# A change to a kernel

A Trainium2 kernel in raw Bass. Each change is traced through the code before it is run; then its result is given, and at the end why.

## The inputs

The reference program's inputs, by name, type and shape:

~~~text
dense_ctx: float32 [1024, 16]
ids: int32 [1024, 32]
tbl_0: float32 [1250, 64]
tbl_1: float32 [12500, 64]
tbl_2: float32 [12500, 64]
tbl_3: float32 [1250, 64]
tbl_4: float32 [125000, 64]
tbl_5: float32 [1250, 64]
tbl_6: float32 [1000, 64]
tbl_7: float32 [12500, 64]
tbl_8: float32 [12500, 64]
tbl_9: float32 [1250, 64]
tbl_10: float32 [12500, 64]
tbl_11: float32 [1250, 64]
tbl_12: float32 [125000, 64]
tbl_13: float32 [125000, 64]
tbl_14: float32 [1000, 64]
tbl_15: float32 [1000, 64]
tbl_16: float32 [12500, 64]
tbl_17: float32 [1000, 64]
tbl_18: float32 [12500, 64]
tbl_19: float32 [1000, 64]
tbl_20: float32 [12500, 64]
tbl_21: float32 [1000, 64]
tbl_22: float32 [1250, 64]
tbl_23: float32 [1000, 64]
tbl_24: float32 [1250, 64]
tbl_25: float32 [1250, 64]
tbl_26: float32 [1000, 64]
tbl_27: float32 [1000, 64]
tbl_28: float32 [1250, 64]
tbl_29: float32 [1000, 64]
tbl_30: float32 [1000, 64]
tbl_31: float32 [1000, 64]
W_top1: float32 [512, 512]
b_top1: float32 [512]
W_top2: float32 [512, 256]
b_top2: float32 [256]
W_top3: float32 [256, 1]
L0_rec_kernel: float32 [64, 496, 64]
~~~

## The kernel

This version passes the check below.

~~~python
import numpy as np
import concourse.bass as bass
from concourse import mybir
from contextlib import ExitStack
BATCH, FIELDS, EMBED, DENSE = 1024, 32, 64, 16
PAIRS = FIELDS * (FIELDS - 1) // 2
HID1, HID2 = 512, 256
P = 128
TILES = FIELDS // 2
SIZE = 256
BLOCKS = BATCH // SIZE
SUBS = SIZE // P
K_ORDER = []
for tile in range(TILES):
    K_ORDER += [((tile, s), (tile, s + 1)) for s in range(0, tile - 1, 2)]
    if tile % 4 == 3:
        K_ORDER.append(((tile - 2, tile - 3), (tile, tile - 1)))
    if tile % 8 == 7:
        K_ORDER.append((tile, None))
NK = len(K_ORDER)
WIDE = (6, 7, 8, 9, 10, 11, 12, 13)
IN_PASSES = [((tile, 0), (tile, 1)) for tile in range(2, TILES)] + [((tile, 2), (tile, 3)) for tile in WIDE]
DOUBLES = [double for double in K_ORDER if double not in IN_PASSES]
ND = len(DOUBLES)
QUADS = ND // 2
SLOTS = 16
ZGROUPS, ZROWS = 2, 4
PASSES = [(tile,) if tile in WIDE else (tile, tile + 1) for tile in range(2, TILES) if tile in WIDE or tile % 2 == 0]
NP = len(PASSES) * SUBS
SUMS = 16
SIDE_ROWS = 2 * (QUADS - SLOTS)
assert NK == 62 and ND == 40 and QUADS == 20 and NP == 22 and len(WIDE) == 8 and 2 * SIDE_ROWS + 16 == 32
def k_of(d):
    return K_ORDER.index(DOUBLES[d])
def self_tile(tile, bank, half, side):
    return tile - 7 + 4 * side + 2 * bank + half
def z_row(d, bank, half, side):
    q, first = divmod(d, 2)
    column_tile = 32 * (2 * first + bank)
    return (side, column_tile + 2 * q + half) if q < SLOTS else (2, column_tile + SIDE_ROWS * side + 2 * (q - SLOTS) + half)
def pass_row(tile, bank, field):
    return 16 * (tile // 2 - 1) + 8 * bank + 4 * (tile % 2) + field
def wide_row(tile, bank, field):
    column_tile, half = divmod(WIDE.index(tile), 2)
    return 32 * column_tile + 2 * SIDE_ROWS + 8 * half + 4 * bank + field - 4
NW = len(WIDE) * SUBS
def tile_of(d):
    return DOUBLES[d][0] if DOUBLES[d][1] is None else DOUBLES[d][1][0]
def pass_of(j):
    return PASSES[j // SUBS], j % SUBS
def by_scalar(j):
    return pass_of(j)[0][0] in WIDE
def wide_passes(k):
    return k // NP * NW + sum(by_scalar(j) for j in range(k % NP))
URING, PRING, CRING, RING, LANES = 3, 8, 3, 5, 8
BURST = 4
RATE = (5, 7)
def quads_behind(n):
    return range(max(0, n // 2 - 3), n // 2 - 1) if n % BURST == BURST - 1 else range(0)
LOOKED_UP = BLOCKS * TILES
SMALL, CHUNKS = 1000, 8
PART = SMALL // CHUNKS
SPLIT = ((0, 112), (112, PART))
FIELD_AT = list(range(FIELDS))
for here, there in ((4, 14), (5, 15), (7, 17), (8, 19), (9, 21)):
    FIELD_AT[here], FIELD_AT[there] = there, here
FRONT = (2, 3, 0, 1, 4)
BY_PRODUCT = tuple(m for m, tile in enumerate(FRONT) if tile >= 2)
PRODUCTS, FIRST_SMALL = len(BY_PRODUCT), 4
def tile_at(m):
    b, tile = divmod(m, TILES)
    return b, FRONT[tile] if b == 0 and tile < len(FRONT) else tile
IN_Z_PS = BY_PRODUCT[1:]
def copied_first(m):
    return max([n + 1 for n in range(m) if (n in IN_Z_PS) == (m in IN_Z_PS)], default=0) if m < len(FRONT) else m
def rows_needed(b, tile):
    return b * TILES + max(FRONT.index(t) if b == 0 and t in FRONT else t for t in range(tile + 1)) + 1
def lane_count(m):
    return 32 * SUBS * (m // LANES + (m % LANES not in BY_PRODUCT))
IN_TURN = [m for m in range(LOOKED_UP) if tile_at(m)[1] >= 4 and m not in BY_PRODUCT]
def tiles_in_front(m):
    place = IN_TURN.index(m) if m in IN_TURN else 0
    return max(0, m - LANES + 1, IN_TURN[place - RING] + 1 if place >= RING else 0)
AHEAD = 30
def pieces_in_front(m):
    return max(0, (4 * m - AHEAD) * (ND + NP) // (4 * TILES))
K_FIRST = [min(d for d, double in enumerate(K_ORDER) if (double[1] or double)[0] == tile) for tile in range(2, TILES)] + [NK]
K_AFTER_TILE = [max(0, tile - 3) for tile in range(2, TILES)]
START, GATHER, LANDING = 3.2, 1.25, 2.35
PIECE, QUAD, TURN, TRANSPOSE, COPY, FOLD, FILL, PRODUCT, COMPARE = 0.87, 0.87, 0.17, 0.33, 0.55, 0.5, 0.23, 3.5, 4.8
class Plan:
    def __init__(self):
        self.order, self.before, self.behind, self.quads, self.sums, self.folded = [], [], [], [], [], []
        self.fill = [0] * LOOKED_UP
        self.now, self.copied, self.issued, self.there, self.done, self.here = 5.6, 0, START, [], [], []
        self.open, self.passes, self.summed, self.folds, self.doubles, self.through, self.marks = [], 0, [], 0, 0, [0], [(0, 0, 0)]
        while self.doubles < BLOCKS * ND:
            self.step()
        while self.open:
            self.add_sums(SUMS, 0)
        if self.folds < BLOCKS:
            self.folded[-1] = self.folds
            self.folds += 1
    def landed(self, m):
        while len(self.there) <= m:
            n = len(self.there)
            if n in BY_PRODUCT:
                self.there.append(6.0 + COMPARE * (tile_at(n)[1] - 1) - PRODUCT)
                continue
            self.issued = max(self.issued, self.done[tiles_in_front(n) - 1] if tiles_in_front(n) else 0, self.through[pieces_in_front(n)]) + 2 * SUBS * GATHER
            self.there.append(self.issued - GATHER + LANDING)
        return self.there[m]
    def count(self):
        m = len(self.done)
        return 2 if m >= TILES and m % 2 == 0 else 1
    def next_there(self):
        return self.landed(len(self.done) + self.count() - 1)
    def left(self):
        n = self.doubles
        while n < BLOCKS * ND and rows_needed(n // ND, tile_of(n % ND)) <= len(self.done):
            n += 1
        return n - self.doubles
    def pass_there(self):
        b, j = divmod(self.passes, NP)
        return b < BLOCKS and len(self.open) < CRING and rows_needed(b, pass_of(j)[0][-1]) <= len(self.done)
    def transpose(self, into):
        m, count = len(self.done), self.count()
        if self.next_there() > self.now:
            if m < len(FRONT) and m not in BY_PRODUCT:
                self.fill[m] = int(0.8 * (self.next_there() - self.now) / FILL)
            self.now = self.next_there()
        into.append((m, count))
        if m in BY_PRODUCT:
            self.now = max(self.now + PRODUCT, 6.0 + COMPARE * (tile_at(m)[1] - 1))
        else:
            self.now += TURN + TRANSPOSE * count
        self.done += [self.now] * count
        self.copied = self.now + COPY
    def step(self):
        left, more = self.left(), len(self.done) < LOOKED_UP
        if more and (left == 0 or left == 1 and len(self.done) < TILES):
            if self.next_there() > self.now and self.pass_there():
                self.add_pass()
                return
            self.transpose(self.here)
            if left == 0:
                if self.left() and self.pass_there():
                    self.add_pass()
                if len(self.done) < TILES or not self.left():
                    return
        self.add_double()
    def append(self, what):
        self.order.append(what)
        self.before.append(self.here)
        self.here = []
        self.behind.append([])
        self.quads.append(range(0))
        self.sums.append([])
        self.folded.append(None)
        self.now += PIECE
        self.through.append(self.now + PIECE)
        self.mark()
        self.add_sums(RATE[len(self.open) == CRING or self.doubles >= (BLOCKS - 1) * ND], 2)
    def mark(self, quads=0):
        self.marks.append((self.now, len(self.order), quads or self.marks[-1][2]))
    def in_front(self, m, part):
        first, last = (next(mark[0] for mark in self.marks if mark[1] == n * (ND + NP)) for n in (1, BLOCKS))
        due = first + (last - first) / (4 * (LOOKED_UP - TILES)) * (4 * (m - TILES) - AHEAD + part)
        return max(mark for mark in self.marks if mark[0] <= max(0, due))
    def add_double(self):
        n = self.doubles
        b, d = divmod(n, ND)
        if self.left() and rows_needed(b, tile_of(d)) == len(self.done):
            self.now = max(self.now, self.copied)
        self.append((b, d, None))
        self.doubles += 1
        if n % BURST == BURST - 1:
            if self.pass_there():
                self.add_pass()
            if self.pass_there() and len(self.open) < 2:
                self.add_pass()
            if len(self.done) < LOOKED_UP and self.next_there() <= self.now - 1.5:
                self.transpose(self.behind[-1])
            self.quads[-1] = quads_behind(n)
            self.now += TURN
            for quad in self.quads[-1]:
                self.now += QUAD
                self.mark(quad + 1)
            self.now += TURN
            if self.summed and len(self.order) > self.summed[0] + 3:
                self.summed.pop(0)
                self.folded[-1] = self.folds
                self.folds += 1
                self.now += FOLD
    def add_pass(self):
        b, j = divmod(self.passes, NP)
        self.append((b, None, j))
        if by_scalar(j):
            self.open.append([len(self.order) - 1, b, j, 0])
        elif j == NP - 1:
            self.summed.append(len(self.order))
        self.passes += 1
    def add_sums(self, count, distance):
        while count > 0 and self.open and self.open[0][0] <= len(self.order) - 1 - distance:
            n, b, j, first = self.open[0]
            end = min(SUMS, first + count)
            count -= end - first
            self.sums[-1].append((b, j, first, end))
            self.open[0][3] = end
            if end == SUMS:
                self.open.pop(0)
PLAN = Plan()
AT = {what: n for n, what in enumerate(PLAN.order)}
PIECES = len(PLAN.order)
SELFS = [(b, d) for b, d, _ in PLAN.order if d is not None and DOUBLES[d][1] is None]
BACK_AT = AT[0, None, PASSES.index(WIDE[0:1]) * SUBS] - 3
assert PIECES == len(AT) == BLOCKS * (ND + NP) and PLAN.folds == BLOCKS
def tower(nc, ids, first_ids, tables, kern, dense, w1, b1, w2, b2, w3, out):
    f32, f32r, u32 = mybir.dt.float32, mybir.dt.float32r, mybir.dt.uint32
    ALU, ACT = mybir.AluOpType, mybir.ActivationFunctionType
    with ExitStack() as ctx:
        def sb(name, shape, dt=f32):
            return ctx.enter_context(nc.sbuf_tensor(name, shape, dt))
        def pb(name, shape):
            return ctx.enter_context(nc.psum_tensor(name, shape, f32))
        def sem(name):
            return ctx.enter_context(nc.semaphore(name))
        k_sb = sb("k_sb", [P, NK, 2, P])
        rows = sb("rows", [P, TILES, BATCH])
        nat = sb("nat", [P, RING, SUBS, P])
        nat03 = sb("nat03", [P, 2, SUBS, 4, P])
        prod = sb("prod", [P, PRING, 2, 2, SIZE])
        with nc.sbuf_tensor("id_row", [1, 2 * SIZE * PRODUCTS], f32r) as id_row, nc.sbuf_tensor("one_row", [1, PART], f32r) as one_row:
            pass
        pass_prod = sb("pass_prod", [P, CRING, 2, 2, SIZE])
        z_nat = sb("z_nat", [P, 2, SUBS, P])
        z_wide = sb("z_wide", [P, SUBS, P])
        zT = sb("zT", [P, ZROWS, BATCH])
        by_self = sb("by_self", [P, 2, 2, SIZE])
        w3_sb = sb("w3_sb", [P, HID2 // P])
        b1_sb = sb("b1_sb", [P, HID1 // P])
        b2_sb = sb("b2_sb", [P, HID2 // P])
        ids_sb = sb("ids_sb", [P, BATCH // P * FIELDS], u32)
        ident = sb("ident", [P, P])
        sel = sb("sel", [P, 62])
        w1_sb, w2_sb = rows[:, :, 0:P], rows[:, 0:HID1 * HID2 // P // P, P:2 * P]
        def cols_of(b):
            return slice(b * SIZE, (b + 1) * SIZE)
        k_flat = k_sb.rearrange("p d s n -> p (d s n)")
        small = [rows[0:PART, n, 2 * SIZE:] for n in range(4)]
        ones = [rows[0:PART, 4 + n, 2 * SIZE:] for n in range(12)] + [zT[0:PART, n, 2 * SIZE:] for n in range(4)]
        for t in range(2, PRODUCTS):
            spare = k_flat[0:PART, (NK - 20 * (t - 1)) * 2 * P:(NK - 20 * (t - 2)) * 2 * P].rearrange("p (x n) -> p x n", n=2 * SIZE)
            small += [spare[:, CHUNKS + h] for h in range(2)]
            ones += [spare[:, c] for c in range(CHUNKS)]
        small = [table.rearrange("p (c n) -> p c n", c=CHUNKS) for table in small]
        one_line = prod.rearrange("p r b s n -> p (r b s n)")[0:1]
        y_sb, row_number = prod[:, PRING - 1, 1, 1], nat03[:, 1, SUBS - 1, 3, 0:CHUNKS]
        small_ids = one_line[:, 0:2 * SIZE * PRODUCTS].bitcast(u32)
        id_numbers = prod.rearrange("p r b s n -> p (r b s n)")[0:PART, 20 * SIZE:20 * SIZE + 2 * SIZE * PRODUCTS].rearrange("p (t n) -> p t n", t=PRODUCTS)
        one_line = one_line[:, 8 * SIZE:8 * SIZE + PART]
        def h1T(g, cols):
            return k_flat[:, g * BATCH + cols.start:g * BATCH + cols.stop]
        def h2T(g, cols):
            return k_flat[:, (4 + g) * BATCH + cols.start:(4 + g) * BATCH + cols.stop]
        u_ps = pb("u_ps", [P, URING, 2, 2, SIZE])
        t_ps = pb("t_ps", [P, 2, SUBS, P])
        z_ps = pb("z_ps", [P, 2, SIZE])
        id_ps = [u_ps[0:PART, URING - 1, n].rearrange("p h n -> p (h n)") for n in range(2)]
        u_flat = u_ps.rearrange("p r h s n -> p (r h) (s n)")
        def h_ps(n):
            return u_flat[:, n % 6, :]
        ids_in, ident_zero, ident_ready = sem("ids_in"), sem("ident_zero"), sem("ident_ready")
        row_number_ready, ones_ready = sem("row_number_ready"), sem("ones_ready")
        small_ids_in, small_table_in = sem("small_ids_in"), [sem(f"small_table_in{t}") for t in range(PRODUCTS)]
        one_line_ready, one_row_ready, ids_copied, id_row_ready, ids_spread = sem("one_line_ready"), sem("one_row_ready"), sem("ids_copied"), sem("id_row_ready"), sem("ids_spread")
        sel_zero, sel_ready = sem("sel_zero"), sem("sel_ready")
        gathered = [sem(f"gathered{s}") for s in range(LANES)]
        transposed, rows_ready, by_self_in = sem("transposed"), sem("rows_ready"), sem("by_self_in")
        k_in = [sem(f"k_in{n}") for n in range(TILES)]
        u_ready, prod_ready, summed, z_out = sem("u_ready"), sem("prod_ready"), sem("summed"), sem("z_out")
        turned_back, nat_ready, wide_zero, pass_reduced = sem("turned_back"), sem("nat_ready"), sem("wide_zero"), sem("pass_reduced")
        z_zero, pass_summed, z_transposed, zT_out = sem("z_zero"), sem("pass_summed"), sem("z_transposed"), sem("zT_out")
        dense_in = [sem(f"dense_in{b}") for b in range(BLOCKS)]
        w1_in, w2_in, small_in = sem("w1_in"), sem("w2_in"), sem("small_in")
        h1_ps_ready, h1_ready, h2_ps_ready, h2_ready = sem("h1_ps_ready"), sem("h1_ready"), sem("h2_ps_ready"), sem("h2_ready")
        y_ps_ready, y_ready, stored = sem("y_ps_ready"), sem("y_ready"), sem("stored")
        def nat_of(m, s):
            b, tile = tile_at(m)
            return nat03[:, b % 2, s, tile, :] if tile < 4 else nat[:, IN_TURN.index(m) % RING, s, :]
        block_done = [max(AT[b, ND - 1, None], AT[b, None, NP - 1]) + 1 for b in range(BLOCKS)]
        block = ctx.enter_context(nc.Block())
        @block.gpsimd
        def _(pool):
            nc.gpsimd.memset(ident[:], 0.0).then_inc(ident_zero, 1)
            pool.wait_ge(ident_zero, 1)
            nc.gpsimd.affine_select(out=ident[:], in_=ident[:], compare_op=ALU.not_equal, fill=1.0, base=0,
                                    pattern=[[-1, P]], channel_multiplier=1).then_inc(ident_ready, 1)
            nc.gpsimd.iota(row_number[:], [[1, CHUNKS]], base=0, channel_multiplier=CHUNKS,
                           allow_small_or_imprecise_dtypes=True).then_inc(row_number_ready, 1)
            pool.wait_ge(ids_in, 16)
            for m in range(LOOKED_UP):
                if m in BY_PRODUCT:
                    continue
                b, tile = tile_at(m)
                if tiles_in_front(m):
                    pool.wait_ge(transposed, tiles_in_front(m))
                if tile == 0 and b >= 2:
                    pool.wait_ge(prod_ready, AT[b - 2, None, NP - 1] + 1)
                for n in range(SUBS):
                    for h in range(2):
                        _, pieces, quads = PLAN.in_front(m, 2 * n + h)
                        if pieces:
                            pool.wait_ge(u_ready, pieces)
                        if quads:
                            pool.wait_ge(summed, quads)
                        f = 2 * tile + h
                        col = (b * SUBS + n) * FIELDS + f
                        pool.indirect_dma_start(
                            nat_of(m, n)[:, h * EMBED:(h + 1) * EMBED], None, tables[f],
                            bass.IndirectOffsetOnAxis(ids_sb[:, col:col + 1], 0)).then_inc(gathered[m % LANES], 16)
            for m in range(LOOKED_UP - LANES, LOOKED_UP):
                pool.wait_ge(gathered[m % LANES], lane_count(m))
        @block.sync
        def _(sp):
            sp.dma_start(ids_sb[:], ids).then_inc(ids_in, 16)
            sp.dma_start(small_ids, first_ids).then_inc(small_ids_in, 16)
            def small_load(t):
                for h in range(2):
                    table = tables[FIRST_SMALL + 2 * t + h].rearrange("(p c) n -> p c n", c=CHUNKS)
                    for first, end in SPLIT:
                        sp.dma_start(small[2 * t + h][first:end], table[first:end]).then_inc(small_table_in[t], 16)
            for t in range(PRODUCTS):
                small_load(t)
            def by_self_load(n):
                b, d = SELFS[n]
                tile = DOUBLES[d][0]
                sp.wait_ge(rows_ready, b * TILES + tile + 1)
                if n > 0:
                    sp.wait_ge(prod_ready, AT[SELFS[n - 1] + (None,)] + 1)
                for bank in range(2):
                    for half in range(2):
                        t = self_tile(tile, bank, half, 0)
                        sp.dma_start(by_self[EMBED * half:EMBED * (half + 1), :, bank, :],
                                     rows[EMBED * (1 - bank):EMBED * (2 - bank), t:t + 5:4, cols_of(b)]).then_inc(by_self_in, 16)
            def dense_load(b):
                sp.dma_start(z_nat[:, b % 2, :, P - DENSE:P], dense[:, b * SUBS:(b + 1) * SUBS, :]).then_inc(dense_in[b], 16)
            for n, (first, end) in enumerate(zip(K_FIRST, K_FIRST[1:])):
                if K_AFTER_TILE[n] == 8:
                    by_self_load(0)
                if n == 0:
                    sp.wait_ge(gathered[FRONT.index(0)], lane_count(FRONT.index(0)))
                if K_AFTER_TILE[n]:
                    sp.wait_ge(transposed, K_AFTER_TILE[n])
                sp.dma_start(k_sb[:, first:end], kern[:, first:end]).then_inc(k_in[n + 2], 16)
            sp.dma_start(w3_sb[:], w3).then_inc(small_in, 16)
            sp.dma_start(b1_sb[:], b1).then_inc(small_in, 16)
            sp.dma_start(b2_sb[:], b2).then_inc(small_in, 16)
            sp.wait_ge(z_zero, 1)
            dense_load(0)
            dense_load(1)
            by_self_load(1)
            sp.wait_ge(prod_ready, block_done[0])
            sp.dma_start(w1_sb, w1).then_inc(w1_in, 16)
            sp.dma_start(w2_sb, w2).then_inc(w2_in, 16)
            for b in range(1, BLOCKS):
                by_self_load(2 * b)
                if b + 1 < BLOCKS:
                    sp.wait_ge(z_transposed, b)
                    dense_load(b + 1)
                by_self_load(2 * b + 1)
            sp.wait_ge(y_ready, 1)
            sp.dma_start(out.rearrange("o (k n) -> (o k) n", k=4), y_sb[0:P:32, :]).then_inc(stored, 16)
            sp.wait_ge(stored, 16)
        @block.scalar
        def _(act):
            def rows_out(m, count):
                b, tile = tile_at(m)
                act.wait_ge(transposed, m + count)
                if m in IN_Z_PS:
                    nc.scalar.activation(rows[:, tile, cols_of(b)], z_ps[:, 0], ACT.Copy).then_inc(rows_ready, 1)
                else:
                    nc.scalar.activation(rows[:, tile:tile + count, cols_of(b)],
                                         t_ps[:, 0:count].rearrange("p t n c -> p t (n c)"), ACT.Copy).then_inc(rows_ready, count)
            def add_along(b, j, first, end):
                tiles, s = pass_of(j)
                if first == 0:
                    act.wait_ge(prod_ready, AT[b, None, j] + 1)
                    if b > 0 and tiles == WIDE[0:1] and s == 0:
                        act.wait_ge(summed, b * QUADS)
                for x in range(first, end):
                    bank, t, field = x // 8, x // 4 % 2, x % 4
                    of = pass_prod[:, (b * NP + j) % CRING, bank, t, field * EMBED:(field + 1) * EMBED]
                    if t == 1:
                        row = wide_row(tiles[0], bank, 4 + field)
                        to = z_wide[:, s, row:row + 1]
                    else:
                        row = pass_row(tiles[0], bank, field)
                        to = z_nat[:, b % 2, s, row:row + 1]
                    op = nc.scalar.activation(of, of, ACT.Copy, accum_out=to)
                if end == SUMS:
                    op.then_inc(pass_summed, 1)
            def z_evacuate(b, g):
                act.wait_ge(summed, b * QUADS + min(QUADS, (g + 1) * SLOTS))
                if g == 0:
                    nc.scalar.activation(zT[:, 0:2, cols_of(b)], z_ps[:], ACT.Copy).then_inc(z_out, 1)
                else:
                    nc.scalar.activation(zT[:, 2, cols_of(b)], z_ps[:, 0, :], ACT.Copy).then_inc(z_out, 1)
            def zT_evacuate(b):
                act.wait_ge(z_transposed, b + 1)
                nc.scalar.activation(zT[:, ZROWS - 1, cols_of(b)], t_ps[:, 0].rearrange("p n c -> p (n c)"), ACT.Copy).then_inc(zT_out, 1)
            act.wait_ge(ident_ready, 1)
            nc.scalar.activation(y_sb[:, 0:1], ident[:, 0:1], ACT.Copy)
            for t in range(PRODUCTS):
                act.wait_ge(ids_spread, t + 1)
                nc.scalar.activation(id_numbers[:, t], id_ps[t % 2], ACT.Copy).then_inc(ids_copied, 1)
            for n, (b, d, j) in enumerate(PLAN.order):
                for m, count in PLAN.before[n]:
                    if m == len(FRONT):
                        act.wait_ge(z_zero, 1)
                        act.wait_ge(wide_zero, 1)
                    rows_out(m, count)
                for which in PLAN.sums[n]:
                    add_along(*which)
                for m, count in PLAN.behind[n]:
                    rows_out(m, count)
                if n == BACK_AT:
                    act.wait_ge(turned_back, 1)
                    nc.scalar.activation(nat03[:, 0, :, 2:4, :].rearrange("p s t c -> p t s c"), t_ps[:], ACT.Copy).then_inc(nat_ready, 1)
                for q in PLAN.quads[n]:
                    if q % QUADS in (SLOTS - 1, QUADS - 1):
                        z_evacuate(q // QUADS, q % QUADS // SLOTS)
                if PLAN.folded[n] is not None:
                    zT_evacuate(PLAN.folded[n])
            z_evacuate(BLOCKS - 1, ZGROUPS - 1)
            act.wait_ge(small_in, 48)
            def h1_out(n):
                m, cols = n % 4, slice(n // 4 * 512, (n // 4 + 1) * 512)
                act.wait_ge(h1_ps_ready, n + 1)
                nc.scalar.activation(h1T(m, cols), h_ps(n), ACT.Relu, bias=b1_sb[:, m:m + 1]).then_inc(h1_ready, 1)
            for n in range(8):
                h1_out(n)
            for n in range(4):
                m, cols = n % 2, slice(n // 2 * 512, (n // 2 + 1) * 512)
                act.wait_ge(h2_ps_ready, n + 1)
                nc.scalar.activation(h2T(m, cols), h_ps(8 + n), ACT.Relu, bias=b2_sb[:, m:m + 1]).then_inc(h2_ready, 1)
            act.wait_ge(y_ps_ready, 1)
            nc.scalar.activation(y_sb[0:97, :], h_ps(12)[0:97, 0:(BATCH // 4)], ACT.Copy).then_inc(y_ready, 1)
        @block.vector
        def _(dve):
            nc.vector.memset(one_line, 1.0).then_inc(one_line_ready, 1)
            nc.vector.memset(sel[:], 0.0).then_inc(sel_zero, 1)
            nc.vector.memset(z_nat[:], 0.0).then_inc(z_zero, 1)
            nc.vector.memset(z_wide[:], 0.0).then_inc(wide_zero, 1)
            dve.wait_ge(one_line_ready, 1)
            nc.vector.tensor_copy(one_row[:], one_line).then_inc(one_row_ready, 1)
            dve.wait_ge(sel_zero, 1)
            nc.vector.memset(sel[0:EMBED, 30:31], 1.0).then_inc(sel_ready, 1)
            nc.vector.memset(sel[EMBED:P, 31:32], 1.0).then_inc(sel_ready, 1)
            dve.wait_ge(small_ids_in, 16)
            for t in range(PRODUCTS):
                part = slice(2 * SIZE * t, 2 * SIZE * (t + 1))
                nc.vector.tensor_copy(id_row[:, part], small_ids[:, part]).then_inc(id_row_ready, 1)
            dve.wait_ge(row_number_ready, 1)
            for n in range(PRODUCTS * CHUNKS):
                t, c = divmod(n, CHUNKS)
                dve.wait_ge(ids_copied, t + 1)
                for h in range(2):
                    half = slice(SIZE * h, SIZE * (h + 1))
                    nc.vector.tensor_scalar(ones[n][:, half], id_numbers[:, t, half], row_number[0:PART, c:c + 1], None, ALU.is_equal).then_inc(ones_ready, 1)
            def multiply_double(n, b, d):
                u, a = u_ps[:, n % URING], b * ND + d
                to = prod[:, a % PRING]
                dve.wait_ge(u_ready, n + 1)
                if a >= PRING:
                    dve.wait_ge(summed, (a - PRING) // 2 + 1)
                one, two = DOUBLES[d]
                if two is not None:
                    by = rows[:, one[1]:two[1] + 1:two[1] - one[1], cols_of(b)]
                    nc.vector.tensor_tensor(to, u, by.unsqueeze(1).to_broadcast([P, 2, 2, SIZE]), ALU.mult).then_inc(prod_ready, 1)
                else:
                    dve.wait_ge(by_self_in, 64 * (SELFS.index((b, d)) + 1))
                    nc.vector.tensor_tensor(to, u, by_self.rearrange("p s b n -> p b s n"), ALU.mult).then_inc(prod_ready, 1)
            def multiply_pass(n, b, j):
                u, k = u_ps[:, n % URING], b * NP + j
                dve.wait_ge(u_ready, n + 1)
                if k >= CRING and by_scalar((k - CRING) % NP):
                    dve.wait_ge(pass_summed, wide_passes(k - CRING + 1))
                tiles, s = pass_of(j)
                if tiles[0] in WIDE:
                    if b == 0:
                        dve.wait_ge(nat_ready, 1)
                    by = nat03[:, b % 2, s].rearrange("p (x t) n -> p x (t n)", x=2).unsqueeze(1)
                else:
                    by = nat03[:, b % 2, s, 0:2].rearrange("p t n -> p (t n)").unsqueeze(1).unsqueeze(1)
                nc.vector.tensor_tensor(pass_prod[:, k % CRING], u, by.to_broadcast([P, 2, 2, SIZE]), ALU.mult).then_inc(prod_ready, 1)
                if not by_scalar(j):
                    row = pass_row(tiles[0], 0, 0)
                    if b >= 2:
                        dve.wait_ge(z_transposed, b - 1)
                    dve.wait_ge(prod_ready, n + 1)
                    nc.vector.tensor_reduce(z_nat[:, b % 2, s, row:row + SUMS], pass_prod[:, k % CRING].rearrange("p h t (f n) -> p (h t f) n", f=4),
                                            mybir.AxisListType.X, ALU.add).then_inc(pass_reduced, 1)
            for n, (b, d, j) in enumerate(PLAN.order):
                if d is not None:
                    multiply_double(n, b, d)
                else:
                    multiply_pass(n, b, j)
        @block.tensor
        def _(pe):
            def fill(n, count):
                if count and n >= URING:
                    pe.wait_ge(prod_ready, n - URING + 1)
                for _ in range(count):
                    nc.tensor.matmul(u_ps[:, n % URING, 0, 0, 0:P], ident[:], ident[:], start=True, stop=True)
            def transpose(m, count, folds, turned):
                for t in range(m, m + count):
                    pe.wait_ge(gathered[t % LANES], lane_count(t))
                pe.wait_ge(rows_ready, copied_first(m))
                if folds:
                    pe.wait_ge(zT_out, folds)
                if turned:
                    pe.wait_ge(nat_ready, 1)
                for t in range(count):
                    for s in range(SUBS):
                        op = nc.tensor.transpose(t_ps[:, t, s, :], nat_of(m + t, s), ident[:])
                op.then_inc(transposed, count)
            def turn_back(tiles):
                pe.wait_ge(rows_ready, tiles)
                for t in range(2):
                    for s in range(SUBS):
                        op = nc.tensor.transpose(t_ps[:, t, s, :], rows[:, 2 + t, s * P:(s + 1) * P], ident[:])
                op.then_inc(turned_back, 1)
            def spread_ids(t):
                pe.wait_ge(id_row_ready, t + 1)
                if t >= 2:
                    pe.wait_ge(ids_copied, t - 1)
                nc.tensor.matmul(id_ps[t % 2], one_row[:], id_row[:, 2 * SIZE * t:2 * SIZE * (t + 1)], start=True, stop=True).then_inc(ids_spread, 1)
            def look_up(m):
                t = tile_at(m)[1] - 2
                place = z_ps[:, 0] if m in IN_Z_PS else t_ps[:, 0].rearrange("p s n -> p (s n)")
                pe.wait_ge(small_table_in[t], 16 * len(SPLIT) * 2)
                if copied_first(m):
                    pe.wait_ge(rows_ready, copied_first(m))
                for c in range(CHUNKS):
                    for h in range(2):
                        pe.wait_ge(ones_ready, 2 * (t * CHUNKS + c) + h + 1)
                        op = nc.tensor.matmul(place[EMBED * h:EMBED * (h + 1)], small[2 * t + h][:, c],
                                              ones[t * CHUNKS + c][:, SIZE * h:SIZE * (h + 1)], start=c == 0, stop=c == CHUNKS - 1)
                op.then_inc(transposed, 1)
            def fold(b, tiles):
                pe.wait_ge(pass_summed, (b + 1) * NW)
                pe.wait_ge(pass_reduced, (b + 1) * (NP - NW))
                pe.wait_ge(dense_in[b], 16)
                pe.wait_ge(rows_ready, tiles)
                if b > 0:
                    pe.wait_ge(zT_out, b)
                for s in range(SUBS):
                    op = nc.tensor.transpose(t_ps[:, 0, s, :], z_nat[:, b % 2, s, :], ident[:])
                op.then_inc(z_transposed, 1)
            def interact(n, b, d):
                if n >= URING:
                    pe.wait_ge(prod_ready, n - URING + 1)
                pe.wait_ge(rows_ready, rows_needed(b, tile_of(d)))
                for side in range(2):
                    u = u_ps[:, n % URING, :, side, :]
                    if DOUBLES[d][1] is not None:
                        tile = DOUBLES[d][side][0]
                        for h in range(2):
                            part = slice(EMBED * h, EMBED * (h + 1))
                            op = nc.tensor.matmul(u[:, h, :], k_sb[part, k_of(d), side, :], rows[part, tile, cols_of(b)], start=True, stop=True)
                    else:
                        for turn in range(2):
                            for h in range(2):
                                half = turn ^ h
                                tile = self_tile(DOUBLES[d][0], h, half, side)
                                part, into = slice(EMBED * h, EMBED * (h + 1)), slice(EMBED * half, EMBED * (half + 1))
                                op = nc.tensor.matmul(u[into, h, :], k_sb[part, k_of(d), side, into],
                                                      rows[part, tile, cols_of(b)], start=True, stop=True)
                op.then_inc(u_ready, 1)
            def interact_pass(n, b, j):
                tiles, s = pass_of(j)
                at = b * SIZE + s * P
                if n >= URING:
                    pe.wait_ge(prod_ready, n - URING + 1)
                pe.wait_ge(rows_ready, rows_needed(b, tiles[-1]))
                for t, tile in enumerate(tiles):
                    k = K_ORDER.index(((tile, 0), (tile, 1)))
                    for h in range(2):
                        part = slice(EMBED * h, EMBED * (h + 1))
                        if tile in WIDE:
                            op = nc.tensor.matmul(u_ps[:, n % URING, h].rearrange("p x n -> p (x n)"), rows[part, tile, at:at + P],
                                                  k_sb[part, k:k + 2].rearrange("p d s n -> p (d s n)"), start=True, stop=True)
                        else:
                            op = nc.tensor.matmul(u_ps[:, n % URING, h, t, :], rows[part, tile, at:at + P],
                                                  k_sb[part, k].rearrange("p s n -> p (s n)"), start=True, stop=True)
                op.then_inc(u_ready, 1)
            def add_up(quad):
                b, q = divmod(quad, QUADS)
                g, slot = divmod(q, SLOTS)
                if slot == 0 and (b, g) != (0, 0):
                    pe.wait_ge(z_out, b * ZGROUPS + g)
                pe.wait_ge(prod_ready, AT[b, 2 * q + 1, None] + 1)
                a, last = 2 * quad, slot == SLOTS - 1 or q == QUADS - 1
                if g == 0:
                    for k in range(4):
                        op = nc.tensor.matmul(z_ps[32 * k:32 * k + 32, :, :], sel[:, 30 - 2 * slot:62 - 2 * slot],
                                              prod[:, (a + k // 2) % PRING, k % 2], start=slot == 0, stop=last)
                else:
                    for side in range(2):
                        row = SIDE_ROWS * side + 2 * slot
                        for k in range(4):
                            op = nc.tensor.matmul(z_ps[32 * k:32 * k + 32, 0, :], sel[:, 30 - row:62 - row],
                                                  prod[:, (a + k // 2) % PRING, k % 2, side], start=slot == side == 0, stop=False)
                    if last:
                        pe.wait_ge(pass_summed, (b + 1) * NW)
                        for s in range(SUBS):
                            for k in range(4):
                                op = nc.tensor.matmul(z_ps[32 * k:32 * k + 32, 0, s * P:(s + 1) * P], z_wide[:, s, 32 * k:32 * k + 32], ident[:],
                                                      start=False, stop=s == SUBS - 1)
                op.then_inc(summed, 1)
            pe.wait_ge(ident_ready, 1)
            pe.wait_ge(one_row_ready, 1)
            fill(0, 4)
            for t in range(PRODUCTS):
                spread_ids(t)
            pe.wait_ge(sel_ready, 2)
            k_here, tiles, folds = 1, 0, 0
            for n, (b, d, j) in enumerate(PLAN.order):
                for m, count in PLAN.before[n]:
                    fill(n, PLAN.fill[m])
                    if m in BY_PRODUCT:
                        look_up(m)
                    else:
                        transpose(m, count, folds, n > BACK_AT)
                    tiles += count
                needed = tile_of(d) if d is not None else pass_of(j)[0][-1]
                while k_here < needed:
                    k_here += 1
                    pe.wait_ge(k_in[k_here], 16)
                if d is not None:
                    interact(n, b, d)
                else:
                    interact_pass(n, b, j)
                for m, count in PLAN.behind[n]:
                    transpose(m, count, folds, n > BACK_AT)
                    tiles += count
                if n == BACK_AT:
                    turn_back(tiles)
                for quad in PLAN.quads[n]:
                    add_up(quad)
                if PLAN.folded[n] is not None:
                    fold(PLAN.folded[n], tiles)
                    folds += 1
            for quad in range(BLOCKS * QUADS - BURST // 2, BLOCKS * QUADS):
                add_up(quad)
            def h1_product(n):
                m, cols = n % 4, slice(n // 4 * 512, (n // 4 + 1) * 512)
                for r in range(ZROWS):
                    op = nc.tensor.matmul(h_ps(n), w1_sb[:, r * (HID1 // P) + m, :], zT[:, r, cols], start=r == 0, stop=r == ZROWS - 1)
                op.then_inc(h1_ps_ready, 1)
            pe.wait_ge(w1_in, 16)
            pe.wait_ge(z_out, (BLOCKS - 2) * ZGROUPS)
            pe.wait_ge(zT_out, BLOCKS - 2)
            pe.wait_ge(prod_ready, PIECES)
            for n in range(4):
                h1_product(n)
            pe.wait_ge(z_out, BLOCKS * ZGROUPS)
            pe.wait_ge(zT_out, BLOCKS)
            for n in range(4, 8):
                if n >= 6:
                    pe.wait_ge(h1_ready, n - 5)
                h1_product(n)
            pe.wait_ge(w2_in, 16)
            for n in range(4):
                m, cols = n % 2, slice(n // 2 * 512, (n // 2 + 1) * 512)
                pe.wait_ge(h1_ready, max(4 * (n // 2 + 1), n + 3))
                for g in range(HID1 // P):
                    op = nc.tensor.matmul(h_ps(8 + n), w2_sb[:, g * (HID2 // P) + m, :], h1T(g, cols), start=g == 0, stop=g == HID1 // P - 1)
                op.then_inc(h2_ps_ready, 1)
            pe.wait_ge(small_in, 48)
            for g in range(HID2 // P):
                for k in range(4):
                    if k % 2 == 0:
                        pe.wait_ge(h2_ready, k + g + 1)
                    op = nc.tensor.matmul(h_ps(12)[32 * k:32 * k + 1, 0:(BATCH // 4)], w3_sb[:, g:g + 1], h2T(g, slice(k * (BATCH // 4), (k + 1) * (BATCH // 4))),
                                          start=g == 0, stop=g == HID2 // P - 1)
            op.then_inc(y_ps_ready, 1)
def kernel(**inputs):
    import concourse.bacc as bacc
    from concourse.bass_utils import run_bass_kernel_spmd
    nc = bacc.Bacc("TRN2", target_bir_lowering=False, num_devices=1)
    arrays = {}
    def dram(name, a):
        a = np.ascontiguousarray(a)
        arrays[name] = a
        return nc.dram_tensor(name, a.shape, mybir.dt.from_np(a.dtype), kind="ExternalInput").ap()
    k_in = np.asarray(inputs["L0_rec_kernel"])
    w1_in = np.asarray(inputs["W_top1"])
    first = [r * (2 * FIELDS - r - 1) // 2 - r - 1 for r in range(FIELDS)]
    k_rows = np.zeros((2, EMBED, NK, 2, 2, EMBED), k_in.dtype)
    w1_rows = np.zeros((ZROWS, P, HID1), w1_in.dtype)
    for k, double in enumerate(K_ORDER):
        for side in range(2):
            for bank in range(2):
                for half in range(2):
                    if double[1] is not None:
                        tile, s = double[side]
                        moves, other = FIELD_AT[2 * tile + bank], FIELD_AT[2 * s + half]
                    else:
                        t = self_tile(double[0], bank, half, side)
                        moves, other = FIELD_AT[2 * t + bank], FIELD_AT[2 * t + 1 - bank]
                    pair = first[min(moves, other)] + max(moves, other)
                    k_rows[bank, :, k, side, half] = k_in[:, pair] if moves > other else k_in[:, pair].T
                    if double in DOUBLES:
                        w1_rows[z_row(DOUBLES.index(double), bank, half, side)] = w1_in[pair]
                    elif s >= 2:
                        w1_rows[2, wide_row(tile, bank, 2 * s + half)] = w1_in[pair]
                    else:
                        w1_rows[ZROWS - 1, pass_row(tile, bank, 2 * s + half)] = w1_in[pair]
    w1_rows[ZROWS - 1, P - DENSE:P] = w1_in[PAIRS:]
    ids = np.asarray(inputs["ids"])[:, FIELD_AT]
    first_ids = ids[0:SIZE, FIRST_SMALL:FIRST_SMALL + 2 * PRODUCTS].T.reshape(1, -1).view(np.uint32)
    ids = ids.reshape(BATCH // P, P, FIELDS).transpose(1, 0, 2).reshape(P, -1).view(np.uint32)
    args = [dram("ids", ids), dram("first_ids", first_ids), [dram(f"tbl_{f}", np.asarray(inputs[f"tbl_{f}"])) for f in FIELD_AT],
            dram("kern", k_rows.reshape(P, NK, 2, P)), dram("dense", np.asarray(inputs["dense_ctx"]).reshape(BATCH // P, P, DENSE).transpose(1, 0, 2)),
            dram("w1", w1_rows.transpose(1, 0, 2).reshape(P, -1, P)), dram("b1", np.asarray(inputs["b_top1"]).reshape(-1, P).T),
            dram("w2", np.asarray(inputs["W_top2"]).reshape(-1, P, HID2).transpose(1, 0, 2).reshape(P, -1, P)),
            dram("b2", np.asarray(inputs["b_top2"]).reshape(-1, P).T),
            dram("w3", np.asarray(inputs["W_top3"]).reshape(-1, P).T)]
    out = nc.dram_tensor("out", (1, BATCH), mybir.dt.float32, kind="ExternalOutput").ap()
    tower(nc, *args, out)
    r = run_bass_kernel_spmd(nc, [arrays], core_ids=[0])
    return r.results[0]["out"].reshape(BATCH, 1)
~~~

## The check

Each version is built for the chip and then run in the instruction-level simulator with its race detector on. The run must end, and the outputs must be finite and agree with the reference within bounds. A version can fail by a data race, a semaphore race, a deadlock, NaN or inf, wrong values, a read of memory that it has not written, or a refusal by the build. The simulator fills memory that was never written with NaN and refuses most reads of bytes that still belong to an earlier tile.

## Change 1, to the kernel above

~~~diff
--- before.py
+++ after.py
@@ -18,7 +18,7 @@
     if tile % 8 == 7:
         K_ORDER.append((tile, None))
 NK = len(K_ORDER)
-WIDE = (6, 7, 8, 9, 10, 11, 12, 13)
+WIDE, REDUCED = (8, 9, 10, 11), (2, 14)
 IN_PASSES = [((tile, 0), (tile, 1)) for tile in range(2, TILES)] + [((tile, 2), (tile, 3)) for tile in WIDE]
 DOUBLES = [double for double in K_ORDER if double not in IN_PASSES]
 ND = len(DOUBLES)
@@ -29,7 +29,7 @@
 NP = len(PASSES) * SUBS
 SUMS = 16
 SIDE_ROWS = 2 * (QUADS - SLOTS)
-assert NK == 62 and ND == 40 and QUADS == 20 and NP == 22 and len(WIDE) == 8 and 2 * SIDE_ROWS + 16 == 32
+assert NK == 62 and ND == 44 and QUADS == 22 and NP == 18 and len(WIDE) == 4 and 2 * SIDE_ROWS + 8 == 32
 def k_of(d):
     return K_ORDER.index(DOUBLES[d])
 def self_tile(tile, bank, half, side):
@@ -41,17 +41,17 @@
 def pass_row(tile, bank, field):
     return 16 * (tile // 2 - 1) + 8 * bank + 4 * (tile % 2) + field
 def wide_row(tile, bank, field):
-    column_tile, half = divmod(WIDE.index(tile), 2)
-    return 32 * column_tile + 2 * SIDE_ROWS + 8 * half + 4 * bank + field - 4
-NW = len(WIDE) * SUBS
+    return 32 * WIDE.index(tile) + 2 * SIDE_ROWS + 4 * bank + field - 4
+WIDE_DONE = SUBS * (PASSES.index(WIDE[-1:]) + 1 - 1)
+NS = NP - len(REDUCED) * SUBS
 def tile_of(d):
     return DOUBLES[d][0] if DOUBLES[d][1] is None else DOUBLES[d][1][0]
 def pass_of(j):
     return PASSES[j // SUBS], j % SUBS
 def by_scalar(j):
-    return pass_of(j)[0][0] in WIDE
-def wide_passes(k):
-    return k // NP * NW + sum(by_scalar(j) for j in range(k % NP))
+    return pass_of(j)[0][0] not in REDUCED
+def scalar_passes(k):
+    return k // NP * NS + sum(by_scalar(j) for j in range(k % NP))
 URING, PRING, CRING, RING, LANES = 3, 8, 3, 5, 8
 BURST = 4
 RATE = (5, 7)
@@ -60,6 +60,8 @@
 LOOKED_UP = BLOCKS * TILES
 SMALL, CHUNKS = 1000, 8
 PART = SMALL // CHUNKS
+BY_VECTOR = 6
+BY_SCALAR = CHUNKS - BY_VECTOR
 SPLIT = ((0, 112), (112, PART))
 FIELD_AT = list(range(FIELDS))
 for here, there in ((4, 14), (5, 15), (7, 17), (8, 19), (9, 21)):
@@ -85,9 +87,9 @@
 def pieces_in_front(m):
     return max(0, (4 * m - AHEAD) * (ND + NP) // (4 * TILES))
 K_FIRST = [min(d for d, double in enumerate(K_ORDER) if (double[1] or double)[0] == tile) for tile in range(2, TILES)] + [NK]
-K_AFTER_TILE = [max(0, tile - 3) for tile in range(2, TILES)]
+K_AFTER_TILE = [{8: 4, 9: 4, 10: 8}.get(tile, max(0, tile - 3)) for tile in range(2, TILES)]
 START, GATHER, LANDING = 3.2, 1.25, 2.35
-PIECE, QUAD, TURN, TRANSPOSE, COPY, FOLD, FILL, PRODUCT, COMPARE = 0.87, 0.87, 0.17, 0.33, 0.55, 0.5, 0.23, 3.5, 4.8
+PIECE, QUAD, TURN, TRANSPOSE, COPY, FOLD, FILL, PRODUCT, COMPARE = 0.87, 0.87, 0.17, 0.33, 0.55, 0.5, 0.23, 3.5, 3.8
 class Plan:
     def __init__(self):
         self.order, self.before, self.behind, self.quads, self.sums, self.folded = [], [], [], [], [], []
@@ -213,7 +215,7 @@
 AT = {what: n for n, what in enumerate(PLAN.order)}
 PIECES = len(PLAN.order)
 SELFS = [(b, d) for b, d, _ in PLAN.order if d is not None and DOUBLES[d][1] is None]
-BACK_AT = AT[0, None, PASSES.index(WIDE[0:1]) * SUBS] - 3
+BACK_AT = next(n for n in range(PIECES) if PLAN.quads[n])
 assert PIECES == len(AT) == BLOCKS * (ND + NP) and PLAN.folds == BLOCKS
 def tower(nc, ids, first_ids, tables, kern, dense, w1, b1, w2, b2, w3, out):
     f32, f32r, u32 = mybir.dt.float32, mybir.dt.float32r, mybir.dt.uint32
@@ -272,6 +274,7 @@
             return u_flat[:, n % 6, :]
         ids_in, ident_zero, ident_ready = sem("ids_in"), sem("ident_zero"), sem("ident_ready")
         row_number_ready, ones_ready = sem("row_number_ready"), sem("ones_ready")
+        distance_ready, ones_by_act = sem("distance_ready"), sem("ones_by_act")
         small_ids_in, small_table_in = sem("small_ids_in"), [sem(f"small_table_in{t}") for t in range(PRODUCTS)]
         one_line_ready, one_row_ready, ids_copied, id_row_ready, ids_spread = sem("one_line_ready"), sem("one_row_ready"), sem("ids_copied"), sem("id_row_ready"), sem("ids_spread")
         sel_zero, sel_ready = sem("sel_zero"), sem("sel_ready")
@@ -346,7 +349,7 @@
             def dense_load(b):
                 sp.dma_start(z_nat[:, b % 2, :, P - DENSE:P], dense[:, b * SUBS:(b + 1) * SUBS, :]).then_inc(dense_in[b], 16)
             for n, (first, end) in enumerate(zip(K_FIRST, K_FIRST[1:])):
-                if K_AFTER_TILE[n] == 8:
+                if n == 10 - 2:
                     by_self_load(0)
                 if n == 0:
                     sp.wait_ge(gathered[FRONT.index(0)], lane_count(FRONT.index(0)))
@@ -391,11 +394,11 @@
                 for x in range(first, end):
                     bank, t, field = x // 8, x // 4 % 2, x % 4
                     of = pass_prod[:, (b * NP + j) % CRING, bank, t, field * EMBED:(field + 1) * EMBED]
-                    if t == 1:
+                    if tiles[0] in WIDE and t == 1:
                         row = wide_row(tiles[0], bank, 4 + field)
                         to = z_wide[:, s, row:row + 1]
                     else:
-                        row = pass_row(tiles[0], bank, field)
+                        row = pass_row(tiles[0] if tiles[0] in WIDE else tiles[t], bank, field)
                         to = z_nat[:, b % 2, s, row:row + 1]
                     op = nc.scalar.activation(of, of, ACT.Copy, accum_out=to)
                 if end == SUMS:
@@ -464,6 +467,8 @@
             dve.wait_ge(row_number_ready, 1)
             for n in range(PRODUCTS * CHUNKS):
                 t, c = divmod(n, CHUNKS)
+                if c >= BY_VECTOR:
+                    continue
                 dve.wait_ge(ids_copied, t + 1)
                 for h in range(2):
                     half = slice(SIZE * h, SIZE * (h + 1))
@@ -485,7 +490,7 @@
                 u, k = u_ps[:, n % URING], b * NP + j
                 dve.wait_ge(u_ready, n + 1)
                 if k >= CRING and by_scalar((k - CRING) % NP):
-                    dve.wait_ge(pass_summed, wide_passes(k - CRING + 1))
+                    dve.wait_ge(pass_summed, scalar_passes(k - CRING + 1))
                 tiles, s = pass_of(j)
                 if tiles[0] in WIDE:
                     if b == 0:
@@ -544,13 +549,16 @@
                     pe.wait_ge(rows_ready, copied_first(m))
                 for c in range(CHUNKS):
                     for h in range(2):
-                        pe.wait_ge(ones_ready, 2 * (t * CHUNKS + c) + h + 1)
+                        if c < BY_VECTOR:
+                            pe.wait_ge(ones_ready, 2 * (t * BY_VECTOR + c) + h + 1)
+                        else:
+                            pe.wait_ge(ones_by_act, t * BY_SCALAR + c - BY_VECTOR + 1)
                         op = nc.tensor.matmul(place[EMBED * h:EMBED * (h + 1)], small[2 * t + h][:, c],
                                               ones[t * CHUNKS + c][:, SIZE * h:SIZE * (h + 1)], start=c == 0, stop=c == CHUNKS - 1)
                 op.then_inc(transposed, 1)
             def fold(b, tiles):
-                pe.wait_ge(pass_summed, (b + 1) * NW)
-                pe.wait_ge(pass_reduced, (b + 1) * (NP - NW))
+                pe.wait_ge(pass_summed, (b + 1) * NS)
+                pe.wait_ge(pass_reduced, (b + 1) * (NP - NS))
                 pe.wait_ge(dense_in[b], 16)
                 pe.wait_ge(rows_ready, tiles)
                 if b > 0:
@@ -613,7 +621,7 @@
                             op = nc.tensor.matmul(z_ps[32 * k:32 * k + 32, 0, :], sel[:, 30 - row:62 - row],
                                                   prod[:, (a + k // 2) % PRING, k % 2, side], start=slot == side == 0, stop=False)
                     if last:
-                        pe.wait_ge(pass_summed, (b + 1) * NW)
+                        pe.wait_ge(pass_summed, b * NS + WIDE_DONE)
                         for s in range(SUBS):
                             for k in range(4):
                                 op = nc.tensor.matmul(z_ps[32 * k:32 * k + 32, 0, s * P:(s + 1) * P], z_wide[:, s, 32 * k:32 * k + 32], ident[:],
~~~

### Trace

1. The hunks, in order.
   - `WIDE` becomes (8, 9, 10, 11), and `REDUCED = (2, 14)` is new.
   - The assert gets new constants.
   - `wide_row` is rewritten, `WIDE_DONE` and `NS` replace `NW`, and `by_scalar` and `scalar_passes` are redefined.
   - `BY_VECTOR = 6` and `BY_SCALAR = 2` are new.
   - `K_AFTER_TILE` changes for tiles 8, 9 and 10, and COMPARE changes in the plan model.
   - `BACK_AT` becomes the first piece with quads.
   - Semaphores `distance_ready` and `ones_by_act` are added.
   - `by_self_load(0)` moves to n == 8 of the kern loop.
   - `add_along` chooses its destination rows differently.
   - The vector loop over `ones` skips c >= 6.
   - `multiply_pass` waits by `scalar_passes`.
   - `look_up` waits on `ones_ready` or `ones_by_act`.
   - `fold` counts by `NS`.
   - The last matmuls of `add_up` wait for `b * NS + WIDE_DONE`.

2. Do the constants hold? K_ORDER still has 62 entries. IN_PASSES has 14 + 4 = 18, so ND = 44 and QUADS = 22. PASSES is (2,3), (4,5), (6,7), 8, 9, 10, 11, (12,13), (14,15), which is nine, so NP = 18. SIDE_ROWS = 2 * 6 = 12, and 24 + 8 = 32. The assert is satisfied. PIECES is 4 * 62 = 248.

3. Do the z rows collide? For q from 16 to 21, `z_row` gives 12 * side + 0..11, which is rows 0..23 of a column tile. `wide_row` gives 24 + 4 * bank + field - 4 with field 4..7, which is 24..31. The ranges are disjoint and fill 32. The `sel` offset in group 1 peaks at row = 12 + 10 = 22, slice 8:40, within 62 columns.

4. Are the scalar counts right? The reduced passes are (2,3) and (14,15), four with SUBS = 2, so NS = 14. `PASSES.index((11,))` is 6, so `WIDE_DONE` = 2 * (6 + 1 - 1) = 12. The passes finished by Scalar through tile 11 are (4,5), (6,7), 8, 9, 10, 11, twice each, which is 12. In block 1 the wait is 14 + 12 = 26, again the second half of tile 11. `fold` waits for 14 and 4 per block, which matches the increments of `pass_summed` and `pass_reduced`.

5. Do the new non-wide sums land well? For tiles (4,5), `pass_row(tiles[t], bank, field)` gives 16 + 8 * bank + 4 * t + field, matching the w1 packing. Their operand is `pass_prod[:, slot, bank, t, ...]`, where `multiply_pass` put the product for tile t of that bank. For reuse of `z_nat` at b = 2, Vector's wait on `z_transposed` in its (2,3) pass comes before its later `prod_ready` increments, and Scalar waits on those. That closes it.

6. Do the earlier kern loads overwrite lookup scratch? Cumulative K_ORDER counts are 15 after tile 7, 19 after tile 8, 23 after tile 9 and 28 after tile 10. The scratch for t = 2 begins at double NK - 20 = 42, inside tile 13's load (40..45), whose wait is still `transposed` >= 10. Tiles 8, 9 and 10 write doubles 15..27, clear of it. `by_self_load(0)` waits for 8 rows, and the kern loads for tiles up to 7 precede it on Sync, so no circular wait appears there.

7. Is `BACK_AT` early enough and legal? A burst at double n = 3 gives range(0, 0), which is empty. At n = 7 it gives range(0, 2), so `BACK_AT` is the piece of double 7. `turn_back` waits for `rows_ready` at the number of tiles turned so far, which covers rows 2 and 3. Scalar's copy raises `nat_ready`, and later transposes wait on it through `n > BACK_AT`.

8. The lookup needs its one-hot operands. Vector now executes `if c >= BY_VECTOR: continue`, so for t = 0 it writes `ones[0]`..`ones[5]` and raises `ones_ready` 12 times. For all three products the total is 36. `look_up` waits `2 * (t * BY_VECTOR + c) + h + 1`, which is 1..12 for t = 0 and at most 36 for t = 2. That half matches.

9. Who writes `ones[6]` and `ones[7]`, and who raises `ones_by_act`? The Tensor queue reads `pe.wait_ge(ones_by_act, t * BY_SCALAR + c - BY_VECTOR + 1)`. For t = 0, c = 6 the value is 1, for c = 7 it is 2, and for t = 2, c = 7 it is 6. The Scalar block before the plan loop is `act.wait_ge(ident_ready, 1)`, one activation to `y_sb`, then three copies `id_numbers[:, t]` with `.then_inc(ids_copied, 1)`. No hunk adds to it. The only Scalar hunk is in `add_along`, and the offset between old and new lines is +3 at both the `add_along` hunk and the Vector hunk (391 to 394, 464 to 467), so nothing was inserted between them. `distance_ready` is likewise only declared: Pool makes no distance and raises nothing. No instruction anywhere increments `ones_by_act`.

10. Could the wait be skipped? The first tile of the plan is m = 0, which is in `BY_PRODUCT` (FRONT[0] = 2), so Tensor calls `look_up(0)` before its first piece. After c = 0..5 it reaches c = 6, h = 0 and waits for `ones_by_act` >= 1 with the semaphore at 0. Every later Tensor instruction comes behind that wait in its program. `transposed` stays at 0, Scalar waits in `rows_out` for 1, and Vector waits for `u_ready` >= 1. Pool blocks on a positive `transposed` or `u_ready` wait, and Sync on its first positive `K_AFTER_TILE` wait.

11. Can another failure come first? The matmuls before the stop read `ones` chunks 0..5, each behind its own `ones_ready` value, and the small tables behind `small_table_in`. The unwritten `ones[6]` is never read because the wait stands in front of it. Operand shapes and buffers do not grow. The reassigned passes lie after the stop.

12. Weighing: the row and count changes are consistent. The lookup's Scalar share has a consumer but no producer, and that stop happens on every schedule, at the first lookup. The forecast is a hang of the Tensor queue at `ones_by_act`, with all other engines stuck behind it.

Verdict before the run: it deadlocks (chance of passing: 2 in 100).

### Result

The version deadlocked.

~~~text
DeadlockException: Deadlock detected!
simulate(): machine quiescent with 38 timeline(s) still parked — deadlock:
  core 0 I-112: parked on SemWait { wait: SyncWait { sync_type: semaphore, id: 145, ant_name: Some("u_ready"), wait_mode: sem_ge_imm, wait_value: Some(1), wait_reg: None }, receive_overhead_ns: 8 }
  core 0 I-1315: parked on SemWait { wait: SyncWait { sync_type: semaphore, id: 126, ant_name: Some("transposed"), wait_mode: sem_ge_imm, wait_value: Some(1), wait_reg: None }, receive_overhead_ns: 0 }
  core 0 I-1412: parked on SemWait { wait: SyncWait { sync_type: semaphore, id: 126, ant_name: Some("transposed"), wait_mode: sem_ge_imm, wait_value: Some(1), wait_reg: None }, receive_overhead_ns: 8 }
  core 0 I-2572: parked on SemWait { wait: SyncWait { sync_type: semaphore, id: 145, ant_name: Some("u_ready"), wait_mode: sem_ge_imm, wait_value: Some(1), wait_reg: None }, receive_overhead_ns: 7 }
[cut]
~~~

## Trying a fix

Step 9 found it: nothing raises `ones_by_act`. The printed waits, `u_ready` >= 1 (I-112, I-2572) and `transposed` >= 1 (I-1315, I-1412), are its followers; Tensor's own `ones_by_act` >= 1 likely lies in the cut. Scalar must write both chunks, each behind a `distance_ready` wait.

~~~diff
--- before.py
+++ after.py
@@ -259,4 +259,5 @@
         one_line = prod.rearrange("p r b s n -> p (r b s n)")[0:1]
         y_sb, row_number = prod[:, PRING - 1, 1, 1], nat03[:, 1, SUBS - 1, 3, 0:CHUNKS]
+        unit = nat03[:, 1, SUBS - 1, 3, CHUNKS:CHUNKS + 1]
         small_ids = one_line[:, 0:2 * SIZE * PRODUCTS].bitcast(u32)
         id_numbers = prod.rearrange("p r b s n -> p (r b s n)")[0:PART, 20 * SIZE:20 * SIZE + 2 * SIZE * PRODUCTS].rearrange("p (t n) -> p t n", t=PRODUCTS)
@@ -275,5 +276,5 @@
         ids_in, ident_zero, ident_ready = sem("ids_in"), sem("ident_zero"), sem("ident_ready")
         row_number_ready, ones_ready = sem("row_number_ready"), sem("ones_ready")
-        distance_ready, ones_by_act = sem("distance_ready"), sem("ones_by_act")
+        distance_ready, ones_by_act, unit_ready = sem("distance_ready"), sem("ones_by_act"), sem("unit_ready")
         small_ids_in, small_table_in = sem("small_ids_in"), [sem(f"small_table_in{t}") for t in range(PRODUCTS)]
         one_line_ready, one_row_ready, ids_copied, id_row_ready, ids_spread = sem("one_line_ready"), sem("one_row_ready"), sem("ids_copied"), sem("id_row_ready"), sem("ids_spread")
@@ -302,4 +303,5 @@
             nc.gpsimd.iota(row_number[:], [[1, CHUNKS]], base=0, channel_multiplier=CHUNKS,
                            allow_small_or_imprecise_dtypes=True).then_inc(row_number_ready, 1)
+            nc.gpsimd.memset(unit, 1.0).then_inc(unit_ready, 1)
             pool.wait_ge(ids_in, 16)
             for m in range(LOOKED_UP):
@@ -418,4 +420,13 @@
                 act.wait_ge(ids_spread, t + 1)
                 nc.scalar.activation(id_numbers[:, t], id_ps[t % 2], ACT.Copy).then_inc(ids_copied, 1)
+            act.wait_ge(row_number_ready, 1)
+            act.wait_ge(unit_ready, 1)
+            for n in range(PRODUCTS * BY_SCALAR):
+                t, c = n // BY_SCALAR, BY_VECTOR + n % BY_SCALAR
+                one_hot = ones[t * CHUNKS + c]
+                act.wait_ge(ids_copied, t + 1)
+                nc.scalar.activation(one_hot, id_numbers[:, t], ACT.Square, bias=row_number[0:PART, c:c + 1], scale=-1.0).then_inc(distance_ready, 1)
+                act.wait_ge(distance_ready, n + 1)
+                nc.scalar.activation(one_hot, one_hot, ACT.Relu, bias=unit[0:PART], scale=-1.0).then_inc(ones_by_act, 1)
             for n, (b, d, j) in enumerate(PLAN.order):
                 for m, count in PLAN.before[n]:
~~~

Scalar now raises `ones_by_act` six times, matching Tensor's highest value. Relu of 1 minus the squared whole-number distance is exactly 1 or 0. `unit` lies beside `row_number`, in bytes first gathered into after `transposed` >= 12, behind all lookups. Risks are the form of the activation calls and a hidden stop in the reshuffled pass plan, whose sums and folds were not replayed in full. Passing is more likely than not. Chance of passing: 77 in 100.

The patched version passed the check.

The pass confirms that Tensor gets past its first lookup, that the six chunks are right within the bounds, and that no stop was hidden behind; the patched version was not run on a chip. It cures the fault. "Scalar must write both chunks" is too strong: Vector could, at the cost of the split. All six chunks now precede `rows_out(0, ...)`; those of t = 2 could follow it.

## Why change 1 failed

A wait for a positive count with no producer never ends. The rule comes from the code: the wait in `look_up` and the increments it counts have to be written as a pair. Before the change, Vector's loop filled all eight chunks of each product and raised `ones_ready` for every one, which protected these lines. The Trainium skill's page on debugging hangs lists unsatisfiable semaphore waits as a cause, so a chip would hang too (not run).

The trace in hindsight. The forecast was right, and by the real cause. Steps 8 to 10 decided it: the consumer's waits of 1 to 6, the search for an increment of `ones_by_act`, and the first lookup in front of every piece. Recounted, the figures hold: 36 increments of `ones_ready`, NS = 14, `WIDE_DONE` = 12, PIECES = 248, doubles 15..27 for tiles 8 to 10. Step 9 also used the equal +3 line offset around the Scalar lines that the diff leaves out, which is sound evidence. Step 7 is wrong in one place: `BACK_AT` is not the piece of double 7. Behind that double, `add_double` calls `add_pass` for both halves of (6,7) before it sets `self.quads[-1]`, so the quads, and `BACK_AT` with them, fall on the piece of the second half, two pieces later. The order that step 7 gives for `turn_back` and `nat_ready` holds there too, and the forecast does not rest on it. The patched version keeps the row, count, load-order and `BACK_AT` changes, so the doubts of steps 3 to 7 are settled for the simulator only.

To carry over. When a change splits a producer's loop between two engines and gives the consumer a second semaphore, find the instructions that write the skipped chunks and raise the new semaphore, and check that none of them stands behind the wait that counts it.
